# Moving the layer-norm scale-and-shift passes from VectorE to ScalarE, with GpSimd preparing a per-row bias

A Trainium2 kernel in raw Bass, reviewed for correctness before it was run.

## The reference

~~~python
import numpy as np
import jax
import jax.numpy as jnp
def _softmax(x, axis=-1):
    return jax.nn.softmax(x, axis=axis)
def _gelu(x):
    return jax.nn.gelu(x, approximate=True)
def _silu(x):
    return jax.nn.silu(x)
def _sigmoid(x):
    return jax.nn.sigmoid(x)
def _layernorm(x, axis=-1, eps=1e-05):
    m = jnp.mean(x, axis=axis, keepdims=True)
    v = jnp.var(x, axis=axis, keepdims=True)
    return (x - m) / jnp.sqrt(v + eps)
def _scatter_add(tgt, idx, src, axis=0):
    return tgt.at[idx].add(src)
def _segment_sum(src, seg, n):
    return jax.ops.segment_sum(src, seg, n)
kernel_name = 'mk_sandwich_d1_jaxref_r8_681cf9'
def setup_inputs(seed: int=0):
    np.random.seed(seed)
    _w = jnp.asarray
    def _L0_attn_setup():
        import jax, jax.numpy as jnp
        import numpy as np
        H = 16
        NB = 64
        NH = 6
        key = jax.random.key(seed)
        k = jax.random.split(key, 6)
        E = 128
        B, S = (2, 256)
        return {'x': jax.random.normal(k[0], (B, S, E), jnp.float32), 'Wq': jax.random.normal(k[1], (E, E), jnp.float32) * E ** (-0.5), 'bq': jax.random.normal(k[2], (E,), jnp.float32) * 0.02, 'Wv': jax.random.normal(k[3], (E, E), jnp.float32) * E ** (-0.5), 'bv': jax.random.normal(k[4], (E,), jnp.float32) * 0.02, 'hyperplanes': jax.random.normal(k[5], (E // H + 1, NH), jnp.float32)}
    _L0_attn_in = _L0_attn_setup()
    def _L0_ffn_setup():
        import jax, jax.numpy as jnp
        import numpy as np
        D_IN, D_HID = (128, 512)
        def _ternary(key, shape):
            return jax.random.randint(key, shape, -1, 2).astype(jnp.float32)
        def _tlin(x, w, s):
            return jnp.einsum('bsi,oi->bso', x, w) * s
        key = jax.random.key(seed)
        ks = jax.random.split(key, 12)
        inv = lambda fan: 1.0 / np.sqrt(fan).astype(np.float32)
        return {'x': jax.random.normal(ks[0], (4, 256, D_IN), dtype=jnp.float32), 'w1_w': _ternary(ks[1], (D_HID, D_IN)), 'w1_s': jax.random.uniform(ks[2], (D_HID,), dtype=jnp.float32) * inv(D_IN), 'w2_w': _ternary(ks[3], (D_HID, D_IN)), 'w2_s': jax.random.uniform(ks[4], (D_HID,), dtype=jnp.float32) * inv(D_IN), 'h1_w': _ternary(ks[5], (D_HID, D_HID)), 'h1_s': jax.random.uniform(ks[6], (D_HID,), dtype=jnp.float32) * inv(D_HID), 'h2_w': _ternary(ks[7], (D_HID, D_HID)), 'h2_s': jax.random.uniform(ks[8], (D_HID,), dtype=jnp.float32) * inv(D_HID), 'w3_w': _ternary(ks[9], (D_IN, D_HID)), 'w3_s': jax.random.uniform(ks[10], (D_IN,), dtype=jnp.float32) * inv(D_HID)}
    _L0_ffn_in = _L0_ffn_setup()
    _d = {'L0_attn_x': _L0_attn_in['x'], 'L0_attn_Wq': _L0_attn_in['Wq'], 'L0_attn_bq': _L0_attn_in['bq'], 'L0_attn_Wv': _L0_attn_in['Wv'], 'L0_attn_bv': _L0_attn_in['bv'], 'L0_attn_hyperplanes': _L0_attn_in['hyperplanes'], 'L0_ffn_w1_w': _L0_ffn_in['w1_w'], 'L0_ffn_w1_s': _L0_ffn_in['w1_s'], 'L0_ffn_w2_w': _L0_ffn_in['w2_w'], 'L0_ffn_w2_s': _L0_ffn_in['w2_s'], 'L0_ffn_h1_w': _L0_ffn_in['h1_w'], 'L0_ffn_h1_s': _L0_ffn_in['h1_s'], 'L0_ffn_h2_w': _L0_ffn_in['h2_w'], 'L0_ffn_h2_s': _L0_ffn_in['h2_s'], 'L0_ffn_w3_w': _L0_ffn_in['w3_w'], 'L0_ffn_w3_s': _L0_ffn_in['w3_s']}
    _x0 = _d['L0_attn_x']
    _d['L0_attn_x'] = jax.random.normal(jax.random.fold_in(jax.random.key(seed), 1), (16, 512, 128), dtype=_x0.dtype)
    del _x0
    return _d
def reference(L0_attn_x, L0_attn_Wq, L0_attn_bq, L0_attn_Wv, L0_attn_bv, L0_attn_hyperplanes, L0_ffn_w1_w, L0_ffn_w1_s, L0_ffn_w2_w, L0_ffn_w2_s, L0_ffn_h1_w, L0_ffn_h1_s, L0_ffn_h2_w, L0_ffn_h2_s, L0_ffn_w3_w, L0_ffn_w3_s):
    def _L0_attn_ref(x, Wq, bq, Wv, bv, hyperplanes):
        import jax, jax.numpy as jnp
        import numpy as np
        H = 16
        NB = 64
        NH = 6
        B, S, E = x.shape
        Dh = E // H
        q = (x @ Wq.T + bq).reshape(B, S, H, Dh)
        v = (x @ Wv.T + bv).reshape(B, S, H, Dh)
        qa = jnp.concatenate([q, jnp.ones((B, S, H, 1), q.dtype)], axis=-1)
        proj = jnp.einsum('bshe,en->bshn', qa, hyperplanes)
        bits = (proj >= 0).astype(jnp.int32)
        buckets = jnp.einsum('bshn,n->bsh', bits, 2 ** jnp.arange(NH, dtype=jnp.int32))
        b_hs = buckets.transpose(0, 2, 1)
        q = q.transpose(0, 2, 1, 3)
        v = v.transpose(0, 2, 1, 3)
        scores = jnp.einsum('bhsd,bhtd->bhst', q, q) / jnp.sqrt(jnp.float32(E))
        same = (b_hs[:, :, :, None] == b_hs[:, :, None, :]).astype(scores.dtype)
        coeff = NB - 2 + same
        attn = jax.nn.softmax(scores * coeff, axis=-1)
        out = jnp.einsum('bhst,bhtd->bhsd', attn, v)
        return out.transpose(0, 2, 1, 3).reshape(B, S, E)
    def _L0_ffn_ref(x, w1_w, w1_s, w2_w, w2_s, h1_w, h1_s, h2_w, h2_s, w3_w, w3_s):
        import jax, jax.numpy as jnp
        import numpy as np
        D_IN, D_HID = (128, 512)
        def _ternary(key, shape):
            return jax.random.randint(key, shape, -1, 2).astype(jnp.float32)
        def _tlin(x, w, s):
            return jnp.einsum('bsi,oi->bso', x, w) * s
        h = jax.nn.silu(_tlin(x, w1_w, w1_s)) * _tlin(x, w2_w, w2_s)
        h = jax.nn.gelu(_tlin(h, h1_w, h1_s), approximate=False)
        h = jax.nn.gelu(_tlin(h, h2_w, h2_s), approximate=False)
        return _tlin(h, w3_w, w3_s)
    x = L0_attn_x
    x = x + _layernorm(_L0_attn_ref(_layernorm(x, axis=-1), L0_attn_Wq, L0_attn_bq, L0_attn_Wv, L0_attn_bv, L0_attn_hyperplanes), axis=-1)
    x = x + _layernorm(_L0_ffn_ref(_layernorm(x, axis=-1), L0_ffn_w1_w, L0_ffn_w1_s, L0_ffn_w2_w, L0_ffn_w2_s, L0_ffn_h1_w, L0_ffn_h1_s, L0_ffn_h2_w, L0_ffn_h2_s, L0_ffn_w3_w, L0_ffn_w3_s), axis=-1)
    return x
_drawn_inputs = setup_inputs
def setup_inputs(seed=0):
    import zlib
    import numpy as np
    out = dict(_drawn_inputs(seed))
    spreads = {}
    factors = {'L0_attn_bv': 3.199}
    for name, (base, spread) in spreads.items():
        noise = np.random.default_rng([zlib.crc32(name.encode()), seed]).standard_normal(out[name].shape)
        drawn = base * np.exp(spread * noise) if base else spread * noise
        out[name] = jnp.asarray(drawn.astype(out[name].dtype))
    for name, factor in factors.items():
        out[name] = (out[name] * factor).astype(out[name].dtype)
    return out
~~~

## The kernel before

This version passed the check below.

Parts that the change does not touch are left out, as marked.

~~~python
from contextlib import ExitStack
import concourse.bass as bass
from concourse import mybir
FP32 = mybir.dt.float32
BF16 = mybir.dt.bfloat16
ALU = mybir.AluOpType
ACT = mybir.ActivationFunctionType
AXIS_X = mybir.AxisListType.X
P = 128
E = 128
H = 16
DH = E // H
NH = 6
BUCKETS = 2 ** NH
SEQ = 512
BATCH = 16
HID = 512
ST = SEQ // P
HT = HID // P
QUADS = H // 4
TILES = H * ST
QT = 4 * ST
PARTS = 3
KROWS = PARTS * PARTS * DH
VW = 32
EPS = 1e-5
GATE_SLOTS = (39, 41, 46, 48)
UP_SLOTS = (43, 45, 49, 54)
FIRST_HIDDEN_SLOTS = (57, 57, 57, 60, 60, 61, 63, 64, 65, 66, 67, 67, 69, 70, 70, 72)
SECOND_HIDDEN_SLOTS = (78, 80, 80, 81, 82, 82, 84, 85, 86, 87, 87, 88, 88, 94, 95, 95)
MULTIPLY_SLOTS = (42, 46, 52, 54)
OUTPUT_SLOTS = (98, 98, 99, 99)
FIRST_GELU_SLOTS = (65, 73)
SECOND_GELU_SLOTS = (85, 95)
F_BANKS = 3
GATE_BANKS = (1, 2, 2, 0)
UP_BANKS = (0, 1, 1, 2)
FIRST_HIDDEN_BANKS = (0, 1, 2, 0)
SECOND_HIDDEN_BANKS = (1, 2, 0, 1)
OUTPUT_BANK = 2
MAX_LAG = 6
PV_LAGS = (26, 27, 28, 28)
COPY_LAG = 29
TRANSPOSE_LAG = 32
DIVIDE_LAGS = (31, 32)
SHARED_LAG = 4
SUB_LAG = 8
EXP_LAG = 11
S_BANKS = 4
SHARED_HEADS = (0, 1, 6, 8, 12, 15)
RING = 16
def sandwich_kernel(nc, x, wqT, bq, wvT, bv, hyper_blocks, hyper_bias, w1T, w2T, h1T, h2T, scales, w3T, w3_s, out):
    ctx = ExitStack()
    with ctx:
        def sb(name, shape, dt=FP32):
            return ctx.enter_context(nc.sbuf_tensor(name, shape, dt))
        def bank(name):
            return ctx.enter_context(nc.psum_tensor(name, [P, SEQ], FP32))
        def sem(name):
            return ctx.enter_context(nc.semaphore(name))
        q_scratch = nc.dram_tensor("q_scratch", [BATCH, PARTS * DH, H * SEQ], BF16, kind="Internal").ap()
        bucket_scratch = nc.dram_tensor("bucket_scratch", [BATCH, H * SEQ], BF16, kind="Internal").ap()
# ... lines 63 to 75 left out
        w3s_sb = sb("w3s_sb", [P, E])
        ident = sb("ident", [P, P])
        ident16 = sb("ident16", [P, P], BF16)
        minus_half = sb("minus_half", [P, ST])
        x_in = sb("x_in", [P, ST, E])
        x_stats = sb("x_stats", [P, ST, 6])
        x_mv = sb("x_mv", [P, ST, 2])
        x_var = sb("x_var", [P, ST])
        x_rstd = sb("x_rstd", [P, ST])
        xnT = sb("xnT", [P, SEQ])
        qT = sb("qT", [P, SEQ])
        q_rest = xnT
        q_parts = sb("q_parts", [P, PARTS, SEQ], BF16)
        v_next = sb("v_next", [P, ST, H, DH])
        proj = sb("proj", [P, ST, NH, H])
        bcol_next = sb("bcol_next", [P, ST, H])
        bcol16 = sb("bcol16", [P, ST, H], BF16)
        brow16 = sb("brow16", [H, SEQ], BF16)
        stat_stack = sb("stat_stack", [P, 2, 4, SEQ], BF16)
# ... lines 95 to 104 left out
        rden = sb("rden", [P, ST, 4])
        spare = sb("spare", [P, 1])
        table_warm = sb("table_warm", [P, 1])
        att = sb("att", [P, ST, E])
        x_res = sb("x_res", [P, ST, E])
        att_stats = sb("att_stats", [P, ST, 6])
        att_mv = sb("att_mv", [P, ST, 2])
        att_var = sb("att_var", [P, ST])
        att_rstd = sb("att_rstd", [P, ST])
        y1 = sb("y1", [P, ST, E])
        y1_kept = sb("y1_kept", [P, ST, E])
        end_stats = sb("end_stats", [P, ST, 6])
        end_mv = sb("end_mv", [P, ST, 2])
        end_var = sb("end_var", [P, ST])
        end_rstd = sb("end_rstd", [P, ST])
        ynT = sb("ynT", [P, SEQ])
        hid_a = sb("hid_a", [P, HT, SEQ])
        hid_b = sb("hid_b", [P, HT, SEQ])
        ffn = sb("ffn", [P, ST, E])
        s_bank = [bank(f"s_bank{n}") for n in range(S_BANKS)]
        f_bank = [bank(f"f_bank{n}") for n in range(F_BANKS)]
        aux_bank = bank("aux_bank")
        projection_in = sem("projection_in")
        ffn_in = sem("ffn_in")
        stacks_clear = sem("stacks_clear")
        v_pad_clear = sem("v_pad_clear")
        consts_made = sem("consts_made")
        x_loaded = sem("x_loaded")
        x_stats_done = sem("x_stats_done")
        x_mv_done = sem("x_mv_done")
        x_var_done = sem("x_var_done")
        x_rstd_done = sem("x_rstd_done")
        xn_done = sem("xn_done")
        xnT_psum = sem("xnT_psum")
        xnT_done = sem("xnT_done")
        q_psum = sem("q_psum")
        q_done = sem("q_done")
        v_psum = sem("v_psum")
        v_next_done = sem("v_next_done")
        proj_psum = sem("proj_psum")
        proj_done = sem("proj_done")
        bits_done = sem("bits_done")
# ... lines 147 to 164 left out
        oT_done = sem("oT_done")
        o_psum = sem("o_psum")
        rden_done = sem("rden_done")
        att_done = sem("att_done")
        x_res_loaded = sem("x_res_loaded")
        att_stats_done = sem("att_stats_done")
        att_mv_done = sem("att_mv_done")
        att_var_done = sem("att_var_done")
        att_rstd_done = sem("att_rstd_done")
        normed_done = sem("normed_done")
        y1_done = sem("y1_done")
        y1_kept_done = sem("y1_kept_done")
        end_stats_done = sem("end_stats_done")
        end_mv_done = sem("end_mv_done")
        end_var_done = sem("end_var_done")
        end_rstd_done = sem("end_rstd_done")
        end_normed_done = sem("end_normed_done")
        yn_done = sem("yn_done")
        ynT_psum = sem("ynT_psum")
        ynT_done = sem("ynT_done")
        w1_psum = sem("w1_psum")
        gate_done = sem("gate_done")
        w2_psum = sem("w2_psum")
        h0_done = sem("h0_done")
        h1_psum = sem("h1_psum")
        h1_done = sem("h1_done")
# ... lines 191 to 197 left out
        PROJECTION_DMAS = 6
        FFN_DMAS = 7
        STACK_DMAS = 1 + PARTS + 1
        x_view = x.rearrange("b (s p) e -> b p s e", p=P)
        out_view = out.rearrange("b (s p) e -> b p s e", p=P)
        def apart(eng):
            eng.sem_inc(waited, 1)
        def by_vector(k):
# ... lines 206 to 211 left out
        POOL_TILES = TILES - len(SHARED_HEADS)
        def pool_tiles(k):
            return sum(not by_vector(n) for n in range(k + 1))
        def quads_at(i, k, lag, attend, feed):
# ... lines 216 to 220 left out
            return []
        def begun(b):
            return not isinstance(b, int) or b > 0
        def stages(eng, iteration):
# ... lines 225 to 236 left out
        def _(sp):
            sp.dma_start(x_in[:], x_view[0]).then_inc(x_loaded, 16)
            for dst, src in (
                (wq_sb[:], wqT), (bq_sb[:], bq.rearrange("(p a) -> p a", a=1)),
# ... lines 241 to 244 left out
            ):
                sp.dma_start(dst, src).then_inc(projection_in, 16)
            def load_ffn_weights():
                for dst, src in (
# ... lines 249 to 254 left out
                ):
                    sp.dma_start(dst, src).then_inc(ffn_in, 16)
            def load_stacks(b, quad):
                slot = quad % 2
                cols = slice(quad * 4 * SEQ, (quad + 1) * 4 * SEQ)
                sp.dma_start(mov_stack[0:KROWS, slot].rearrange("p h n -> p (h n)"),
                             q_scratch[b][:, cols].unsqueeze(0).broadcast_to([PARTS, PARTS * DH, 4 * SEQ])
                             ).then_inc(stack_loaded[slot], 16)
                for i in range(PARTS):
                    rows = slice(i * PARTS * DH, (i + 1) * PARTS * DH)
                    sp.dma_start(stat_stack[rows, slot].rearrange("p h n -> p (h n)"),
                                 q_scratch[b][i * DH:(i + 1) * DH, cols].unsqueeze(0).broadcast_to(
                                     [PARTS, DH, 4 * SEQ])).then_inc(stack_loaded[slot], 16)
                sp.dma_start(brow[:, slot].rearrange("p h n -> p (h n)"),
                             bucket_scratch[b:b + 1, cols].broadcast_to([P, 4 * SEQ])
                             if isinstance(b, int) else
                             bucket_scratch[bass.ds(b, 1), cols].broadcast_to([P, 4 * SEQ])
                             ).then_inc(stack_loaded[slot], 16)
            def store_output(g):
                sp.wait_ge(y2_done, g + 1)
                apart(sp)
                sp.dma_start(out_view[g], ffn[:]).then_inc(out_stored, 16)
            def iteration(i, query, project, attend, feed, finish):
                p, b, f, g = i + 1, i, i - 1, i - 2
                if query and project:
                    sp.wait_ge(xnT_psum, p + 1)
                    apart(sp)
                    sp.dma_start(x_in[:], x_view[p + 1]).then_inc(x_loaded, 16)
                if attend:
                    if begun(b):
                        sp.wait_ge(logits_done, b * TILES)
                        apart(sp)
                    load_stacks(b, 1)
                    if not feed:
                        load_ffn_weights()
                    sp.wait_ge(logits_done, b * TILES + QT)
                    apart(sp)
                    load_stacks(b, 2)
                    if feed:
                        sp.wait_ge(ynT_psum, f + 1)
                        apart(sp)
                    sp.dma_start(x_res[:], x_view[b]).then_inc(x_res_loaded, 16)
                    sp.wait_ge(logits_done, b * TILES + 2 * QT)
                    apart(sp)
                    load_stacks(b, 3)
# ... lines 300 to 312 left out
                if project:
                    if attend:
                        sp.wait_ge(logits_done, b * TILES + 3 * QT)
                        apart(sp)
                    load_stacks(p, 0)
# ... lines 318 to 325 left out
        def _(pe):
            pe.wait_ge(projection_in, 16 * PROJECTION_DMAS)
            pe.wait_ge(consts_made, 4)
            def scores(b, k):
# ... lines 330 to 333 left out
                if k % ST == ST - 1:
                    if begun(b) or k >= 3:
                        pe.wait_ge(logits_done, b * TILES + k - 2)
                elif k % ST == 2 or begun(b) or k >= ST:
                    if k % ST == 2:
                        if begun(b) or k >= MAX_LAG:
                            pe.wait_ge(max_row_done, b * H + (k - MAX_LAG) // ST)
                    else:
                        pe.wait_ge(logits_done, b * TILES + k - 2)
                nc.tensor.matmul(tile_bank(k)[:], stat_stack[:, quad % 2, hh, t * P:(t + 1) * P],
                                 mov_stack[:, quad % 2, hh, :], start=True, stop=True).then_inc(scores_psum, 1)
            def spread_maxima(b, h):
                pe.wait_ge(logits_done, b * TILES + (h + 1) * ST)
                for t in range(ST):
                    last = nc.tensor.transpose(maxima_bank(h)[:, t * P:(t + 1) * P],
                                               rowmax[:, h * ST + t:h * ST + t + 1].broadcast_to([P, P]), ident[:])
                last.then_inc(max_psum, 1)
            def weigh_values(b, quad, j, query, project):
# ... lines 352 to 366 left out
                if j == ST - 1:
                    last.then_inc(pv_psum, 1)
            def transpose_output(b, quad):
                pe.wait_ge(oT_done, b * QUADS + quad + 1)
                for t in range(ST):
                    last = nc.tensor.transpose(aux_bank[:, t * P:(t + 1) * P], oT[:, t * P:(t + 1) * P], ident[:])
                last.then_inc(o_psum, 1)
            def query_step(p, k, attend):
                if k == 51:
                    pe.wait_ge(xn_done, p + 1)
                    if attend:
                        pe.wait_ge(att_done, (p - 2) * QUADS + 2)
                    elif begun(p):
                        pe.wait_ge(brow_done, p)
                    for t in range(ST):
                        last = nc.tensor.transpose(aux_bank[:, t * P:(t + 1) * P], x_in[:, t, :], ident[:])
                    last.then_inc(xnT_psum, 1)
                if k == 54:
                    pe.wait_ge(xnT_done, p + 1)
                    nc.tensor.matmul(aux_bank[:], wq_sb[:], xnT[:], start=True, stop=True).then_inc(q_psum, 1)
            def project_step(p, k, attend):
                if k == 19:
# ... lines 389 to 391 left out
                    for t in range(ST):
                        last = nc.tensor.matmul(aux_bank[:, t * P:(t + 1) * P], xnT[:, t * P:(t + 1) * P], wv_sb[:],
                                                start=True, stop=True)
                    last.then_inc(v_psum, 1)
                if k == 23:
                    pe.wait_ge(v_next_done, p + 1)
                    for t in range(ST):
                        last = nc.tensor.matmul(aux_bank[:, t * NH * H:(t + 1) * NH * H], qT[:, t * P:(t + 1) * P],
                                                hyper_sb[:], start=True, stop=True)
                    last.then_inc(proj_psum, 1)
                if k == 36:
                    pe.wait_ge(consts_made, 5)
# ... lines 404 to 406 left out
                    for t in range(ST):
                        last = nc.tensor.matmul(aux_bank[0:H, t * P:(t + 1) * P], bcol16[:, t, :], ident16[:],
                                                start=True, stop=True)
                    last.then_inc(brow_psum, 1)
            def ffn_step(f, slot, finish):
                if slot == 36:
                    pe.wait_ge(yn_done, f + 1)
                    for t in range(ST):
                        last = nc.tensor.transpose(f_bank[0][:, t * P:(t + 1) * P], x_res[:, t, :], ident[:])
                    last.then_inc(ynT_psum, 1)
                for j in range(HT):
                    col = slice(j * P, (j + 1) * P)
# ... lines 419 to 440 left out
                for n in range(HT * HT):
                    j, k = divmod(n, HT)
                    col = slice(j * P, (j + 1) * P)
                    if slot == FIRST_HIDDEN_SLOTS[n]:
# ... lines 445 to 450 left out
                        if k == HT - 1:
                            last.then_inc(h1_psum, 1)
                    if slot == SECOND_HIDDEN_SLOTS[n]:
                        if n == 0:
# ... lines 455 to 459 left out
                        if k == HT - 1:
                            last.then_inc(h2_psum, 1)
                for t in range(ST):
                    if slot == OUTPUT_SLOTS[t]:
# ... lines 464 to 469 left out
                        if t == ST - 1:
                            last.then_inc(w3_psum, 1)
            def iteration(i, query, project, attend, feed, finish):
                if feed and not finish:
# ... lines 474 to 497 left out
        def _(dve):
            for n in range(NH):
                last = nc.vector.memset(pow2_sb[:, n, :], float(2 ** n))
            last.then_inc(consts_made, 1)
            nc.vector.memset(stat_stack[:], 0.0).then_inc(stacks_clear, 1)
            nc.vector.memset(mov_stack[:], 0.0).then_inc(stacks_clear, 1)
            def coefficients(b, k):
                h, t = divmod(k, ST)
                nc.vector.tensor_scalar(coeff[:, k % 3, :], brow[:, h // 4 % 2, h % 4, :], bcol[:, t, h:h + 1],
                                        float(BUCKETS - 2), ALU.is_equal, ALU.add).then_inc(coeff_done, 1)
            def attend_tile(b, k):
                dve.wait_ge(scores_psum, b * TILES + k + 1)
                dve.wait_ge(coeff_done, b * TILES + k + 1)
                if k % 2 == 0 and (begun(b) or k >= RING):
                    dve.wait_ge(probs_done, b * (TILES // 2) + (k - RING) // 2 + 1)
                if k + 1 < TILES:
                    if (k + 1) % QT == 0:
# ... lines 515 to 519 left out
                nc.vector.tensor_tensor_reduce(
                    out=logits[:, k % RING, :], in0=tile_bank(k)[:], in1=coeff[:, k % 3, :], scale=float(E) ** -0.5,
                    scalar=-3.0e38, op0=ALU.mult, op1=ALU.max, accum_out=rowmax[:, k:k + 1]).then_inc(logits_done, 1)
            def moments(src, stats, mv, stats_done, mv_done, step, n):
                if step == 0:
                    for t in range(ST):
                        last = nc.vector.bn_stats(stats[:, t, :], src[:, t, :])
                    last.then_inc(stats_done, 1)
                else:
                    dve.wait_ge(stats_done, n)
                    apart(dve)
                    for t in range(ST):
                        last = nc.vector.bn_aggr(mv[:, t, :], stats[:, t, :])
                    last.then_inc(mv_done, 1)
            def normalise(dst, src, mv, rstd, done):
                for t in range(ST):
                    last = nc.vector.tensor_scalar(dst[:, t, :], src[:, t, :], mv[:, t, 0:1], rstd[:, t:t + 1],
                                                   ALU.subtract, ALU.mult)
                last.then_inc(done, 1)
            def output_step(b, quad, step):
                o4 = aux_bank[:].rearrange("p (t h w) -> p t h w", t=ST, w=VW)
                if step == 0:
                    dve.wait_ge(o_psum, b * QUADS + quad + 1)
                    nc.vector.reciprocal(rden[:].unsqueeze(3), o4[:, :, :, DH:DH + 1]).then_inc(rden_done, 1)
                else:
                    dve.wait_ge(rden_done, b * QUADS + quad + 1)
                    nc.vector.tensor_tensor(
                        att[:, :, quad * 4 * DH:(quad + 1) * 4 * DH].rearrange("p t (h d) -> p t h d", d=DH),
                        o4[:, :, :, 0:DH], rden[:].unsqueeze(3).broadcast_to([P, ST, 4, DH]),
                        ALU.mult).then_inc(att_done, 1)
            def query_step(p, k):
                if k == 29:
                    dve.wait_ge(x_loaded, 16 * (p + 1))
                    moments(x_in, x_stats, x_mv, x_stats_done, x_mv_done, 0, p + 1)
                if k == 30:
                    moments(x_in, x_stats, x_mv, x_stats_done, x_mv_done, 1, p + 1)
                if k == 42:
                    dve.wait_ge(x_rstd_done, p + 1)
                    normalise(x_in, x_in, x_mv, x_rstd, xn_done)
            def project_step(p, k):
                if k == 19:
                    dve.wait_ge(v_psum, p + 1)
                    if begun(p):
                        dve.wait_ge(v_pad_done, p)
                    if isinstance(p, int) and p == 0:
                        dve.wait_ge(projection_in, 16 * PROJECTION_DMAS)
                    nc.vector.tensor_tensor(v_next[:].rearrange("p t h d -> p t (h d)"),
                                            aux_bank[:].rearrange("p (t e) -> p t e", t=ST),
                                            bv_sb[:].unsqueeze(1).broadcast_to([P, ST, E]), ALU.add).then_inc(v_next_done, 1)
                if k == 23:
                    dve.wait_ge(proj_psum, p + 1)
                    nc.vector.tensor_tensor(proj[:].rearrange("p t n h -> p t (n h)"),
                                            aux_bank[:, 0:ST * NH * H].rearrange("p (t e) -> p t e", t=ST),
                                            hbias_sb[:].rearrange("p n h -> p (n h)").unsqueeze(1).broadcast_to([P, ST, NH * H]),
                                            ALU.add).then_inc(proj_done, 1)
                if k == 24:
                    dve.wait_ge(proj_done, p + 1)
                    nc.vector.scalar_tensor_tensor(out=proj[:].rearrange("p t n h -> p t (n h)"),
                                                   in0=proj[:].rearrange("p t n h -> p t (n h)"), scalar=0.0,
                                                   in1=pow2_sb[:].rearrange("p n h -> p (n h)").unsqueeze(1).broadcast_to([P, ST, NH * H]),
                                                   op0=ALU.is_ge, op1=ALU.mult).then_inc(bits_done, 1)
                if k == 26:
                    dve.wait_ge(bits_done, p + 1)
                    nc.vector.reduce_sum(bcol_next[:], proj[:].rearrange("p t n h -> p t h n"), AXIS_X).then_inc(bcol_next_done, 1)
                if k == 19:
                    dve.wait_ge(q_part_steps, 4 * p + 1)
                    nc.vector.tensor_tensor(q_rest[:], qT[:], q_parts[:, 0, :], ALU.subtract).then_inc(q_part_steps, 1)
                if k == 30:
                    dve.wait_ge(q_part_steps, 4 * p + 3)
                    nc.vector.tensor_tensor(q_parts[:, 2, :], q_rest[:], q_parts[:, 1, :],
                                            ALU.subtract).then_inc(q_part_steps, 1)
            def feed_step(f, k):
                if k == 17:
                    dve.wait_ge(att_done, QUADS * (f + 1))
                    moments(att, att_stats, att_mv, att_stats_done, att_mv_done, 0, 2 * f + 1)
                if k == 18:
                    moments(att, att_stats, att_mv, att_stats_done, att_mv_done, 1, 2 * f + 1)
                if k == 23:
                    dve.wait_ge(att_rstd_done, 2 * f + 1)
                    if begun(f):
                        dve.wait_ge(y1_kept_done, f)
                    normalise(y1, att, att_mv, att_rstd, normed_done)
                if k == 23:
                    dve.wait_ge(normed_done, f + 1)
                    dve.wait_ge(x_res_loaded, 16 * (f + 1))
                    nc.vector.tensor_tensor(y1[:], y1[:], x_res[:], ALU.add).then_inc(y1_done, 1)
                if k == 24:
                    dve.wait_ge(y1_done, f + 1)
                    moments(y1, att_stats, att_mv, att_stats_done, att_mv_done, 0, 2 * f + 2)
                if k == 26:
                    moments(y1, att_stats, att_mv, att_stats_done, att_mv_done, 1, 2 * f + 2)
                if k == 33:
                    dve.wait_ge(att_rstd_done, 2 * f + 2)
                    normalise(x_res, y1, att_mv, att_rstd, yn_done)
                for j, slot in enumerate(MULTIPLY_SLOTS):
                    if k == slot:
                        dve.wait_ge(w2_psum, f * HT + j + 1)
                        dve.wait_ge(gate_done, f * HT + j + 1)
                        nc.vector.scalar_tensor_tensor(
                            out=hid_a[:, j, :], in0=f_bank[UP_BANKS[j]][:], scalar=scales_sb[:, 1, j:j + 1],
                            in1=hid_a[:, j, :], op0=ALU.mult, op1=ALU.mult).then_inc(h0_done, 1)
            def finish_step(g, k):
                if k == 37:
                    dve.wait_ge(w3_psum, g + 1)
                    if isinstance(g, int) and g:
                        dve.wait_ge(out_stored, 16 * g)
                    nc.vector.tensor_tensor(ffn[:], f_bank[OUTPUT_BANK][:].rearrange("p (t e) -> p t e", t=ST),
                                            w3s_sb[:].unsqueeze(1).broadcast_to([P, ST, E]), ALU.mult).then_inc(ffn_done, 1)
                if k == 56:
                    dve.wait_ge(ffn_done, g + 1)
                    moments(ffn, end_stats, end_mv, end_stats_done, end_mv_done, 0, g + 1)
                if k == 56:
                    moments(ffn, end_stats, end_mv, end_stats_done, end_mv_done, 1, g + 1)
                if k == 59:
                    dve.wait_ge(end_rstd_done, g + 1)
                    normalise(ffn, ffn, end_mv, end_rstd, end_normed_done)
                if k == 60:
                    dve.wait_ge(end_normed_done, g + 1)
                    dve.wait_ge(y1_kept_done, g + 1)
                    nc.vector.tensor_tensor(ffn[:], ffn[:], y1_kept[:], ALU.add).then_inc(y2_done, 1)
            def subtract(b, k):
                h = k // ST
                dve.wait_ge(max_row_done, b * H + h + 1)
                nc.vector.tensor_tensor(logits[:, k % RING, :], max_row[:, h % 2, :], logits[:, k % RING, :],
                                        ALU.subtract).then_inc(shared_below_max_done, 1)
            def iteration(i, query, project, attend, feed, finish):
                if query and not project:
                    dve.wait_ge(consts_made, 4)
                    nc.vector.tensor_copy(ident16[:], ident[:]).then_inc(consts_made, 1)
                if feed and not finish:
                    dve.wait_ge(ffn_in, 16 * FFN_DMAS)
                if attend:
                    dve.wait_ge(bcol_next_done, i + 1)
                    nc.vector.tensor_copy(bcol[:], bcol_next[:]).then_inc(bcol_done, 1)
                    dve.wait_ge(stack_loaded[0], 16 * STACK_DMAS * (2 * i + 1))
                    dve.wait_ge(bcol_done, i + 1)
# ... lines 656 to 676 left out
        def _(pool):
            nc.gpsimd.memset(ident[:], 0.0).then_inc(consts_made, 1)
            nc.gpsimd.memset(minus_half[:], -0.5).then_inc(consts_made, 1)
            nc.gpsimd.memset(v_pad[:], 0.0).then_inc(v_pad_clear, 1)
            pool.wait_ge(v_pad_clear, 1)
            nc.gpsimd.memset(v_pad[:, :, :, DH:DH + 1], 1.0).then_inc(v_pad_clear, 1)
            pool.wait_ge(consts_made, 1)
            nc.gpsimd.affine_select(out=ident[:], in_=ident[:], compare_op=ALU.not_equal, fill=1.0, base=0,
                                    pattern=[[-1, P]], channel_multiplier=1).then_inc(consts_made, 1)
            pool.wait_ge(consts_made, 4)
            def rstd(mv, var, out_, ready, var_done, done, n):
                pool.wait_ge(ready, n)
                apart(pool)
                nc.gpsimd.tensor_scalar(var[:], mv[:, :, 1], EPS, 1.0, ALU.add, ALU.mult).then_inc(var_done, 1)
                pool.wait_ge(var_done, n)
                apart(pool)
                nc.gpsimd.tensor_tensor(out_[:], var[:], minus_half[:], ALU.pow).then_inc(done, 1)
            def subtract(b, k):
                h, t = divmod(k, ST)
                if t == 0:
                    pool.wait_ge(max_row_done, b * H + h + 1)
                pool.wait_ge(logits_done, b * TILES + k + 1)
                nc.gpsimd.tensor_tensor(logits[:, k % RING, :], max_row[:, h % 2, :], logits[:, k % RING, :],
                                        ALU.subtract).then_inc(below_max_done, 1)
            def iteration(i, query, project, attend, feed, finish):
                p, b, f, g = i + 1, i, i - 1, i - 2
                for k in range(TILES):
                    if k >= SUB_LAG and attend and not by_vector(k - SUB_LAG):
                        subtract(b, k - SUB_LAG)
                    if k < SUB_LAG and feed and not by_vector(k - SUB_LAG + TILES):
                        subtract(f, k - SUB_LAG + TILES)
                    if query and k == 37:
                        rstd(x_mv, x_var, x_rstd, x_mv_done, x_var_done, x_rstd_done, p + 2)
                    if finish and k == 57:
                        rstd(end_mv, end_var, end_rstd, end_mv_done, end_var_done, end_rstd_done, g + 1)
                    if feed and k == 20:
                        rstd(att_mv, att_var, att_rstd, att_mv_done, att_var_done, att_rstd_done, 2 * f + 1)
                    if feed and k == 29:
                        rstd(att_mv, att_var, att_rstd, att_mv_done, att_var_done, att_rstd_done, 2 * f + 2)
            stages(pool, iteration)
        @block.scalar
        def _(act):
            act.wait_ge(consts_made, 4)
            nc.scalar.activation(table_warm[:], ident[:, 0:1], ACT.Exp)
            act.wait_ge(projection_in, 16 * PROJECTION_DMAS)
            def copy_maxima(b, h):
                act.wait_ge(max_psum, b * H + h + 1)
                nc.scalar.copy(max_row[:, h % 2, :], maxima_bank(h)[:]).then_inc(max_row_done, 1)
            def exponential(b, k):
                h, t = divmod(k, ST)
                act.wait_ge(below_max_done, b * POOL_TILES + pool_tiles(k + 1))
                if by_vector(k + 1):
                    act.wait_ge(shared_below_max_done, (b + 1) * len(SHARED_HEADS) if k + 2 == TILES else
                                b * len(SHARED_HEADS) + SHARED_HEADS.index(h) + 1)
                nc.scalar.activation(probs[:, h // 4 % 2, h % 4, t:t + 2, :], logits[:, k % RING:k % RING + 2, :],
                                     ACT.Exp, scale=-1.0).then_inc(probs_done, 1)
            def copy_output(b, quad):
                act.wait_ge(pv_psum, b * QUADS + quad + 1)
                if begun(b) or quad:
                    act.wait_ge(o_psum, b * QUADS + quad)
                nc.scalar.copy(oT[:], aux_bank[:]).then_inc(oT_done, 1)
            def query_step(p, k):
                if k == 50:
                    act.wait_ge(xnT_psum, p + 1)
                    if begun(p):
                        act.wait_ge(q_part_steps, 4 * p)
                    nc.scalar.copy(xnT[:], aux_bank[:]).then_inc(xnT_done, 1)
                if k == 52:
                    act.wait_ge(q_psum, p + 1)
                    nc.scalar.activation(qT[:], aux_bank[:], ACT.Identity, bias=bq_sb[:]).then_inc(q_done, 1)
                if k == 58:
                    act.wait_ge(q_done, p + 1)
                    if begun(p):
                        act.wait_ge(scratch_written, 4 * 16 * p)
                    nc.scalar.copy(q_parts[:, 0, :], qT[:]).then_inc(q_part_steps, 1)
            def project_step(p, k):
                if k == 24:
                    act.wait_ge(q_part_steps, 4 * p + 2)
                    nc.scalar.copy(q_parts[:, 1, :], q_rest[:]).then_inc(q_part_steps, 1)
                if k == 27:
                    act.wait_ge(bcol_next_done, p + 1)
                    nc.scalar.copy(bcol16[:], bcol_next[:]).then_inc(bcol16_done, 1)
                if k == 40:
                    act.wait_ge(brow_psum, p + 1)
                    nc.scalar.copy(brow16[:], aux_bank[0:H, :]).then_inc(brow_done, 1)
            def ffn_step(f, slot):
                if slot == 14 + TILES:
                    if isinstance(f, int) and f:
                        act.wait_ge(y2_done, f)
                    act.wait_ge(yn_done, f + 1)
                    nc.scalar.copy(y1_kept[:], y1[:]).then_inc(y1_kept_done, 1)
                if slot == 37:
                    act.wait_ge(ynT_psum, f + 1)
                    nc.scalar.copy(ynT[:], f_bank[0][:]).then_inc(ynT_done, 1)
                for pair in range(2):
                    if slot == GATE_SLOTS[2 * pair + 1] + 1:
                        act.wait_ge(w1_psum, f * HT + 2 * pair + 2)
                        for j in (2 * pair, 2 * pair + 1):
                            nc.scalar.activation(hid_a[:, j, :], f_bank[GATE_BANKS[j]][:], ACT.Silu,
                                                 scale=scales_sb[:, 0, j:j + 1]).then_inc(gate_done, 1)
                    if slot == FIRST_GELU_SLOTS[pair]:
                        act.wait_ge(h1_psum, f * HT + 2 * pair + 2)
                        for j in (2 * pair, 2 * pair + 1):
                            nc.scalar.activation(hid_b[:, j, :], f_bank[FIRST_HIDDEN_BANKS[j]][:], ACT.Gelu,
                                                 scale=scales_sb[:, 2, j:j + 1]).then_inc(h1_done, 1)
                    if slot == SECOND_GELU_SLOTS[pair]:
                        act.wait_ge(h2_psum, f * HT + 2 * pair + 2)
                        for j in (2 * pair, 2 * pair + 1):
                            nc.scalar.activation(hid_a[:, j, :], f_bank[SECOND_HIDDEN_BANKS[j]][:], ACT.Gelu,
                                                 scale=scales_sb[:, 3, j:j + 1]).then_inc(h2_done, 1)
            def iteration(i, query, project, attend, feed, finish):
                if feed and not finish:
                    act.wait_ge(ffn_in, 16 * FFN_DMAS)
                for k in range(TILES):
                    if k % ST == MAX_LAG % ST:
# ... lines 792 to 802 left out
                    if k == 15 and attend:
                        act.wait_ge(v_next_done, i + 1)
                        if begun(i):
                            act.wait_ge(pv_psum, i * QUADS)
                        act.wait_ge(v_pad_clear, 2)
                        nc.scalar.copy(v_pad[:, :, :, 0:DH], v_next[:]).then_inc(v_pad_done, 1)
                    if project:
# ... lines 810 to 817 left out
def kernel(L0_attn_x, L0_attn_Wq, L0_attn_bq, L0_attn_Wv, L0_attn_bv, L0_attn_hyperplanes, L0_ffn_w1_w, L0_ffn_w1_s,
# ... lines 819 to 841 left out
    args = {n: nc.dram_tensor(f"in_{n}", a.shape, mybir.dt.from_np(a.dtype), kind="ExternalInput").ap()
            for n, a in arrays.items()}
    out = nc.dram_tensor("out", (BATCH, SEQ, E), FP32, kind="ExternalOutput").ap()
# ... lines 845 to 848 left out
~~~

## The change

The three kinds of layer-norm apply pass (input, attention/residual and final) leave the busy VectorE and become ScalarE Identity activations that compute rstd * x + bias. GpSimd, which already makes rstd, now also makes bias = -mean * rstd and signals it on new semaphores. The VectorE residual adds move a slot or two later so that the ScalarE results arrive in time.

~~~diff
--- before.py
+++ after.py
@@ -81,8 +81,10 @@
         x_stats = sb("x_stats", [P, ST, 6])
         x_mv = sb("x_mv", [P, ST, 2])
         x_var = sb("x_var", [P, ST])
         x_rstd = sb("x_rstd", [P, ST])
+        x_shift = sb("x_shift", [P, ST])
+        x_bias = sb("x_bias", [P, ST])
         xnT = sb("xnT", [P, SEQ])
         qT = sb("qT", [P, SEQ])
         q_rest = xnT
         q_parts = sb("q_parts", [P, PARTS, SEQ], BF16)
@@ -110,14 +112,18 @@
         att_stats = sb("att_stats", [P, ST, 6])
         att_mv = sb("att_mv", [P, ST, 2])
         att_var = sb("att_var", [P, ST])
         att_rstd = sb("att_rstd", [P, ST])
+        att_shift = sb("att_shift", [P, ST])
+        att_bias = sb("att_bias", [P, ST])
         y1 = sb("y1", [P, ST, E])
         y1_kept = sb("y1_kept", [P, ST, E])
         end_stats = sb("end_stats", [P, ST, 6])
         end_mv = sb("end_mv", [P, ST, 2])
         end_var = sb("end_var", [P, ST])
         end_rstd = sb("end_rstd", [P, ST])
+        end_shift = sb("end_shift", [P, ST])
+        end_bias = sb("end_bias", [P, ST])
         ynT = sb("ynT", [P, SEQ])
         hid_a = sb("hid_a", [P, HT, SEQ])
         hid_b = sb("hid_b", [P, HT, SEQ])
         ffn = sb("ffn", [P, ST, E])
@@ -133,8 +139,9 @@
         x_stats_done = sem("x_stats_done")
         x_mv_done = sem("x_mv_done")
         x_var_done = sem("x_var_done")
         x_rstd_done = sem("x_rstd_done")
+        x_bias_done = sem("x_bias_done")
         xn_done = sem("xn_done")
         xnT_psum = sem("xnT_psum")
         xnT_done = sem("xnT_done")
         q_psum = sem("q_psum")
@@ -170,15 +177,17 @@
         att_stats_done = sem("att_stats_done")
         att_mv_done = sem("att_mv_done")
         att_var_done = sem("att_var_done")
         att_rstd_done = sem("att_rstd_done")
+        att_bias_done = sem("att_bias_done")
         normed_done = sem("normed_done")
         y1_done = sem("y1_done")
         y1_kept_done = sem("y1_kept_done")
         end_stats_done = sem("end_stats_done")
         end_mv_done = sem("end_mv_done")
         end_var_done = sem("end_var_done")
         end_rstd_done = sem("end_rstd_done")
+        end_bias_done = sem("end_bias_done")
         end_normed_done = sem("end_normed_done")
         yn_done = sem("yn_done")
         ynT_psum = sem("ynT_psum")
         ynT_done = sem("ynT_done")
@@ -530,13 +539,8 @@
                     apart(dve)
                     for t in range(ST):
                         last = nc.vector.bn_aggr(mv[:, t, :], stats[:, t, :])
                     last.then_inc(mv_done, 1)
-            def normalise(dst, src, mv, rstd, done):
-                for t in range(ST):
-                    last = nc.vector.tensor_scalar(dst[:, t, :], src[:, t, :], mv[:, t, 0:1], rstd[:, t:t + 1],
-                                                   ALU.subtract, ALU.mult)
-                last.then_inc(done, 1)
             def output_step(b, quad, step):
                 o4 = aux_bank[:].rearrange("p (t h w) -> p t h w", t=ST, w=VW)
                 if step == 0:
                     dve.wait_ge(o_psum, b * QUADS + quad + 1)
@@ -552,11 +556,8 @@
                     dve.wait_ge(x_loaded, 16 * (p + 1))
                     moments(x_in, x_stats, x_mv, x_stats_done, x_mv_done, 0, p + 1)
                 if k == 30:
                     moments(x_in, x_stats, x_mv, x_stats_done, x_mv_done, 1, p + 1)
-                if k == 42:
-                    dve.wait_ge(x_rstd_done, p + 1)
-                    normalise(x_in, x_in, x_mv, x_rstd, xn_done)
             def project_step(p, k):
                 if k == 19:
                     dve.wait_ge(v_psum, p + 1)
                     if begun(p):
@@ -593,25 +594,17 @@
                     dve.wait_ge(att_done, QUADS * (f + 1))
                     moments(att, att_stats, att_mv, att_stats_done, att_mv_done, 0, 2 * f + 1)
                 if k == 18:
                     moments(att, att_stats, att_mv, att_stats_done, att_mv_done, 1, 2 * f + 1)
-                if k == 23:
-                    dve.wait_ge(att_rstd_done, 2 * f + 1)
-                    if begun(f):
-                        dve.wait_ge(y1_kept_done, f)
-                    normalise(y1, att, att_mv, att_rstd, normed_done)
-                if k == 23:
+                if k == 24:
                     dve.wait_ge(normed_done, f + 1)
                     dve.wait_ge(x_res_loaded, 16 * (f + 1))
                     nc.vector.tensor_tensor(y1[:], y1[:], x_res[:], ALU.add).then_inc(y1_done, 1)
                 if k == 24:
                     dve.wait_ge(y1_done, f + 1)
                     moments(y1, att_stats, att_mv, att_stats_done, att_mv_done, 0, 2 * f + 2)
                 if k == 26:
                     moments(y1, att_stats, att_mv, att_stats_done, att_mv_done, 1, 2 * f + 2)
-                if k == 33:
-                    dve.wait_ge(att_rstd_done, 2 * f + 2)
-                    normalise(x_res, y1, att_mv, att_rstd, yn_done)
                 for j, slot in enumerate(MULTIPLY_SLOTS):
                     if k == slot:
                         dve.wait_ge(w2_psum, f * HT + j + 1)
                         dve.wait_ge(gate_done, f * HT + j + 1)
@@ -629,12 +622,9 @@
                     dve.wait_ge(ffn_done, g + 1)
                     moments(ffn, end_stats, end_mv, end_stats_done, end_mv_done, 0, g + 1)
                 if k == 56:
                     moments(ffn, end_stats, end_mv, end_stats_done, end_mv_done, 1, g + 1)
-                if k == 59:
-                    dve.wait_ge(end_rstd_done, g + 1)
-                    normalise(ffn, ffn, end_mv, end_rstd, end_normed_done)
-                if k == 60:
+                if k == 62:
                     dve.wait_ge(end_normed_done, g + 1)
                     dve.wait_ge(y1_kept_done, g + 1)
                     nc.vector.tensor_tensor(ffn[:], ffn[:], y1_kept[:], ALU.add).then_inc(y2_done, 1)
             def subtract(b, k):
@@ -683,15 +673,19 @@
             pool.wait_ge(consts_made, 1)
             nc.gpsimd.affine_select(out=ident[:], in_=ident[:], compare_op=ALU.not_equal, fill=1.0, base=0,
                                     pattern=[[-1, P]], channel_multiplier=1).then_inc(consts_made, 1)
             pool.wait_ge(consts_made, 4)
-            def rstd(mv, var, out_, ready, var_done, done, n):
+            def rstd(mv, var, shift, out_, bias, ready, var_done, done, bias_done, n):
                 pool.wait_ge(ready, n)
                 apart(pool)
+                nc.gpsimd.tensor_scalar(shift[:], mv[:, :, 0], -1.0, 0.0, ALU.mult, ALU.add).then_inc(var_done, 1)
                 nc.gpsimd.tensor_scalar(var[:], mv[:, :, 1], EPS, 1.0, ALU.add, ALU.mult).then_inc(var_done, 1)
-                pool.wait_ge(var_done, n)
+                pool.wait_ge(var_done, 2 * n)
                 apart(pool)
                 nc.gpsimd.tensor_tensor(out_[:], var[:], minus_half[:], ALU.pow).then_inc(done, 1)
+                pool.wait_ge(done, n)
+                apart(pool)
+                nc.gpsimd.tensor_tensor(bias[:], shift[:], out_[:], ALU.mult).then_inc(bias_done, 1)
             def subtract(b, k):
                 h, t = divmod(k, ST)
                 if t == 0:
                     pool.wait_ge(max_row_done, b * H + h + 1)
@@ -705,15 +699,15 @@
                         subtract(b, k - SUB_LAG)
                     if k < SUB_LAG and feed and not by_vector(k - SUB_LAG + TILES):
                         subtract(f, k - SUB_LAG + TILES)
                     if query and k == 37:
-                        rstd(x_mv, x_var, x_rstd, x_mv_done, x_var_done, x_rstd_done, p + 2)
+                        rstd(x_mv, x_var, x_shift, x_rstd, x_bias, x_mv_done, x_var_done, x_rstd_done, x_bias_done, p + 2)
                     if finish and k == 57:
-                        rstd(end_mv, end_var, end_rstd, end_mv_done, end_var_done, end_rstd_done, g + 1)
+                        rstd(end_mv, end_var, end_shift, end_rstd, end_bias, end_mv_done, end_var_done, end_rstd_done, end_bias_done, g + 1)
                     if feed and k == 20:
-                        rstd(att_mv, att_var, att_rstd, att_mv_done, att_var_done, att_rstd_done, 2 * f + 1)
+                        rstd(att_mv, att_var, att_shift, att_rstd, att_bias, att_mv_done, att_var_done, att_rstd_done, att_bias_done, 2 * f + 1)
                     if feed and k == 29:
-                        rstd(att_mv, att_var, att_rstd, att_mv_done, att_var_done, att_rstd_done, 2 * f + 2)
+                        rstd(att_mv, att_var, att_shift, att_rstd, att_bias, att_mv_done, att_var_done, att_rstd_done, att_bias_done, 2 * f + 2)
             stages(pool, iteration)
         @block.scalar
         def _(act):
             act.wait_ge(consts_made, 4)
@@ -729,14 +723,22 @@
                     act.wait_ge(shared_below_max_done, (b + 1) * len(SHARED_HEADS) if k + 2 == TILES else
                                 b * len(SHARED_HEADS) + SHARED_HEADS.index(h) + 1)
                 nc.scalar.activation(probs[:, h // 4 % 2, h % 4, t:t + 2, :], logits[:, k % RING:k % RING + 2, :],
                                      ACT.Exp, scale=-1.0).then_inc(probs_done, 1)
+            def normalise(dst, src, rstd, bias, done):
+                for t in range(ST):
+                    last = nc.scalar.activation(dst[:, t, :], src[:, t, :], ACT.Identity, bias=bias[:, t:t + 1],
+                                                scale=rstd[:, t:t + 1])
+                last.then_inc(done, 1)
             def copy_output(b, quad):
                 act.wait_ge(pv_psum, b * QUADS + quad + 1)
                 if begun(b) or quad:
                     act.wait_ge(o_psum, b * QUADS + quad)
                 nc.scalar.copy(oT[:], aux_bank[:]).then_inc(oT_done, 1)
             def query_step(p, k):
+                if k == 42:
+                    act.wait_ge(x_bias_done, p + 1)
+                    normalise(x_in, x_in, x_rstd, x_bias, xn_done)
                 if k == 50:
                     act.wait_ge(xnT_psum, p + 1)
                     if begun(p):
                         act.wait_ge(q_part_steps, 4 * p)
@@ -759,8 +761,17 @@
                 if k == 40:
                     act.wait_ge(brow_psum, p + 1)
                     nc.scalar.copy(brow16[:], aux_bank[0:H, :]).then_inc(brow_done, 1)
             def ffn_step(f, slot):
+                if slot == 22:
+                    act.wait_ge(att_bias_done, 2 * f + 1)
+                    normalise(y1, att, att_rstd, att_bias, normed_done)
+                if slot == 33:
+                    act.wait_ge(att_bias_done, 2 * f + 2)
+                    normalise(x_res, y1, att_rstd, att_bias, yn_done)
+                if slot == 59 + TILES:
+                    act.wait_ge(end_bias_done, f + 1)
+                    normalise(ffn, ffn, end_rstd, end_bias, end_normed_done)
                 if slot == 14 + TILES:
                     if isinstance(f, int) and f:
                         act.wait_ge(y2_done, f)
                     act.wait_ge(yn_done, f + 1)
~~~

## The check

The check is the build for the chip, then a run in the instruction-level simulator with its race detector on. The run must end, and the outputs must be finite and agree with the reference within bounds. The ways it can end:

A. it passes
B. a data race: two accesses to the same memory (SBUF, PSUM or DRAM) that nothing orders, a PSUM bank conflict among them
C. a semaphore race: a wait that different increments can meet, or an increment or clear that is not ordered with a wait and can change what the wait sees
D. deadlock or hang: instructions wait on each other for ever, whether the build finds the cycle, the simulator stops, or the run times out
E. NaN or inf turns up in an output or on the way
F. wrong values: finite, but they differ from the reference by more than the check allows
G. a read of memory that was never written or still holds another tile's data, or an access out of bounds
H. the build refuses the kernel: no space, an operand or instruction that the hardware rules do not allow, or a check of the builder such as low-precision accumulation
I. the chip stops the program with an error

## The review, before the run

**Counts in `rstd`.** Each call makes two `var_done` increments, and call n waits for `2 * n`, so both `shift` and `var` have landed. It then waits `done >= n` before the bias product. `n` is `p + 2`, `g + 1`, `2f + 1` and `2f + 2`, each rising by one per call. ScalarE waits for the same values on `x_bias_done`, `end_bias_done` and `att_bias_done`. `bias_done` follows `done`, so it also covers the `rstd` operand.

**Small tensors reused.**
- `att_*`, first to second call: ScalarE `normed_done` → VectorE add → `y1_done` → stats → `att_mv_done` → GpSimd. Ordered.
- `att_*`, next f: `yn_done` → PE transpose → `ynT` → `w2_psum` → VectorE multiply → next moments → GpSimd. Ordered.
- `x_*`: `xn_done` → `xnT_psum` → x DMA → `x_loaded` → moments → GpSimd. Ordered.
- `end_*`: VectorE waits `end_normed_done` at k=62, before the next moments. Ordered.

**Large tensors.**
- `att`: ScalarE reads it at slot 22. VectorE rewrites quad 0 near k=32, after waiting `normed_done` at k=24. Safe.
- `x_res`: the VectorE read precedes `y1_done`, which precedes `att_bias_done`. The reload waits `ynT_psum`. Safe.
- `x_in`: PE waits `xn_done`; the reload waits `xnT_psum`. Safe.
- `ffn`: the in-place pass follows the moments; the add waits `end_normed_done`. Safe.
- `y1_kept`: its reader moved from k=60 to k=62, still before tile 63. `logits_done` for tile 63 reaches ScalarE through the last head's maxima copy at k=2, before the next copy at k=14. Literal trips also wait `y2_done`.

**Least trusted: `y1`.** The old writer had `dve.wait_ge(y1_kept_done, f)`. That wait is gone.
- The reader `nc.scalar.copy(y1_kept[:], y1[:])` (k=14) and the writer `normalise(y1, att, ...)` (k=22) now share ScalarE.
- In trips with attention a semaphore path still exists. The copy precedes head 3's maxima copy at k=18. GpSimd's `subtract(b, 12)` waits for that `max_row_done` before `rstd` at k=20.
- In the trip with f=15 and no attention that path disappears. `att_bias_done` then traces back only to the output copy at k=13, one slot before the read.
- Only ScalarE program order is left there, for a write after a read. The Trainium skill, "PSUM — Partial Sum Buffer", says the ScalarE queue is strict FIFO, so the write cannot overtake the read. Read-after-write on one engine is the known hazard, and this is not one. A detector that demands a semaphore for every same-engine pair would still report it.

**Deadlock.**
- VectorE 18 → GpSimd 20 → ScalarE 22 → VectorE 24.
- VectorE 26 → GpSimd 29 → ScalarE 33 → PE 36.
- VectorE 30 → GpSimd 37 → ScalarE 42 → PE 51.
- VectorE 56 → GpSimd 57 → ScalarE 59 → VectorE 62.

ScalarE at loop 59 needs maxima of head 13, which is tile 55. VectorE tile 62 needs probabilities through tile 47, which ScalarE reaches by about loop 58. No cycle appears. The final pass at `59 + TILES` runs in the finish trip, including the last one.

**Operands and numerics.** Identity with a `[P, 1]` bias already runs for `qT`, and pointer scales already run for Silu and Gelu. The Trainium skill, "ScalarE: Activation LUTs", lists identity as filler in every table set. The algebra x·rstd − mean·rstd is right; means are not large against the deviations, so cancellation stays near fp32 rounding. A changed hash bit is possible but no likelier than before. The six new tensors take 16 bytes per partition each. No PSUM assignment changes, and nothing unwritten is read.

Chances: A 0.54, B 0.31, C 0.02, D 0.05, E 0.01, F 0.04, G 0.01, H 0.02, I 0.00.

Forecast: A

## The result

The version failed with a data race.

~~~text
RaceCondition: Single-core race (core 0)
WRITE(y1) without proper synchronization with prior op READ(y1) which is Activation instruction #1391, but this WRITE is only synchronized with Activation instructions through #1390.
Prior Instruction I-7005 : ACT TensorCopy wait:S[yn_done]>=15 out=[dt.float32@y1_kept_set:[[512, 128], [1, 512]]] in=[dt.float32@y1_set:[[512, 128], [1, 512]]]  update:S[y1_kept_done]++1
Current Instruction I-7010 : ACT Activation wait:S[att_bias_done]>=31 out=[dt.float32@y1_set:[[512, 128], [1, 128]]] in=[dt.float32@att_set:[[512, 128], [1, 128]], dt.float32@att_bias_set:[[4, 128], [1, 1]], dt.float32@att_rstd_set:[[4, 128], [1, 1]], 0] func=ActivationFunctionType.Identity 
~~~

## The repair

A later version passed the same check. Against the failing version:

~~~diff
--- before.py
+++ after.py
@@ -757,18 +757,20 @@
                     nc.scalar.copy(q_parts[:, 1, :], q_rest[:]).then_inc(q_part_steps, 1)
                 if k == 27:
                     act.wait_ge(bcol_next_done, p + 1)
                     nc.scalar.copy(bcol16[:], bcol_next[:]).then_inc(bcol16_done, 1)
                 if k == 40:
                     act.wait_ge(brow_psum, p + 1)
                     nc.scalar.copy(brow16[:], aux_bank[0:H, :]).then_inc(brow_done, 1)
             def ffn_step(f, slot):
                 if slot == 22:
+                    if begun(f):
+                        act.wait_ge(y1_kept_done, f)
                     act.wait_ge(att_bias_done, 2 * f + 1)
                     normalise(y1, att, att_rstd, att_bias, normed_done)
                 if slot == 33:
                     act.wait_ge(att_bias_done, 2 * f + 2)
                     normalise(x_res, y1, att_rstd, att_bias, yn_done)
                 if slot == 59 + TILES:
                     act.wait_ge(end_bias_done, f + 1)
                     normalise(ffn, ffn, end_rstd, end_bias, end_normed_done)
                 if slot == 14 + TILES:
~~~

## Why

**The pair.** Both accesses to `y1` are on ScalarE.
- The read is `nc.scalar.copy(y1_kept[:], y1[:])` at `slot == 14 + TILES`.
- The write is `normalise(y1, att, att_rstd, att_bias, normed_done)` at `slot == 22`.

The write waits only on `act.wait_ge(att_bias_done, 2 * f + 1)`. Before the change the write was on VectorE and carried `dve.wait_ge(y1_kept_done, f)`. The change dropped that wait.

**Which trip.** The write waits `att_bias_done>=31`, and 2f + 1 = 31 gives f = 15. The copy waits `yn_done>=15`, and f + 1 = 15 gives f = 14. So the copy still has to save batch 14's `y1` while the write stores batch 15's. With `f = i - 1` the write is in trip i = 16. With `BATCH = 16` there is no batch 16 to attend there. Slot 14 + 64 of batch 14 falls at k = 14 of the same trip, eight slots ahead of the write.

**What the wait proves.** Tracing `att_bias_done >= 31` backwards:
- The GpSimd `rstd` call waits `att_mv_done`.
- VectorE's moments at k = 17 wait for all quads through `att_done`.
- Those follow `o_psum`, which follows `oT_done` of the last quad.

With `COPY_LAG = 29`, the last quad's ScalarE copy is due at tile 3·16 + 29 = 77. That is k = 13 of the next trip, one slot before the `y1` copy. The tool says the read is Activation instruction #1391 and the write is synchronized "through #1390". That fits a chain ending just before the read, although the message does not name #1390. No semaphore reaches the read, so the detector reports the pair. It did not accept ScalarE program order alone.

**Why not an earlier trip.** With attention on, ScalarE copies head 3's maxima at k = 18, after the `y1` copy. GpSimd's `subtract` for tile 12 waits for that `max_row_done` before `rstd` at k = 20. So `att_bias_done` then covers the read as a side effect of the attention work. The last feed trip has no such work. The report names that trip, as this reading expects. The dispatch lines for some of these steps are left out, so the slot positions rest on the constants and the visible lines.

**The repair.** It adds `if begun(f):` and `act.wait_ge(y1_kept_done, f)` before the write. For f = 15 the wait needs 15 increments, and the fifteenth comes from batch 14's copy. The write is then ordered after that read in every trip, whatever else the trip contains. The copy precedes the wait in ScalarE's own code, so the wait cannot block itself. `begun` skips the literal f = 0, where there is no earlier copy.

In the detector's terms this is a cure: the ordering now exists explicitly. No other line differs from the failing version, and that version passed the whole check. The new bias arithmetic, the doubled `var_done` count, the moved VectorE slots and the other three `normalise` calls therefore needed no change to pass it.

**Not settled.** The runs do not show whether the hardware could ever have let the write overtake the read. No run of the failing version with the race detector off is shown.

## On a chip

Harm on a chip is not shown. The Trainium skill, "PSUM — Partial Sum Buffer", states that ScalarE's queue is strict FIFO, which makes a later write overtaking an earlier read on the same engine unlikely. The same-engine stale data measured in "VectorE: DVE Perf Modes" is a read after a write, the opposite order, so this may be only the checker's objection.

## The review in hindsight

The review found the right pair, the dropped wait and the exact trip: "In the trip with f=15 and no attention that path disappears." It also placed the end of the semaphore chain one slot before the read, which fits the tool's #1390 and #1391. It then chose A.

The line "Only ScalarE program order is left there, for a write after a read." was right. The step that went wrong came next: it argued from strict FIFO that the write cannot overtake the read, and let that decide the forecast. That is an argument about the chip, but the question was what the race detector accepts. It raised the alternative ("A detector that demands a semaphore for every same-engine pair would still report it") and gave B 0.31, but never closed that suspicion with a line of code.

The kernel gave a hint. It puts semaphores between accesses on one engine even where the second only overwrites, as in `pool.wait_ge(v_pad_clear, 1)` between two GpSimd memsets of `v_pad`. The version that passed also had an explicit wait on `y1_kept_done` before the write. With no semaphore path left for f = 15 and no line in its place, B followed.

## What to carry to other kernels

When an operation moves to another engine, list every wait it had and find a replacement path for each, including waits on an access that now runs on the same engine. This race detector counted a later ScalarE write against an earlier ScalarE read as unordered when no semaphore covered the read. Check the last trips separately, because ordering that comes by accident through other work vanishes when that work stops.
